# A change to a kernel

A Trainium2 kernel in raw Bass. Each change is traced through the code before it is run; then its result is given, and at the end why.

## The inputs

From the reference program:

~~~python
kernel_name = 'mk_recurrent_d2_jaxref_r4_f5de78'
~~~

The reference program's inputs, by name, type and shape:

~~~text
L0_attn_x: float32 [8, 512, 256]
L0_attn_w_qkv: float32 [768, 256]
L0_attn_w_swiglu: float32 [512, 256]
L0_attn_w_out: float32 [256, 256]
L0_ffn_router_w1: float32 [256, 128]
L0_ffn_router_w2: float32 [128, 16]
L0_ffn_w1: float32 [16, 256, 512]
L0_ffn_w2: float32 [16, 256, 512]
L0_ffn_w3: float32 [16, 512, 256]
L1_attn_ln_scale: float32 [256]
L1_attn_ln_bias: float32 [256]
L1_attn_wq: float32 [256, 256]
L1_attn_wk: float32 [256, 256]
L1_attn_wv: float32 [256, 256]
L1_ffn_Wr: float32 [256, 8]
L1_ffn_rb: float32 [8]
L1_ffn_W1: float32 [8, 256, 512]
L1_ffn_W2: float32 [8, 512, 256]
L1_ffn_W3: float32 [8, 256, 512]
L1_ffn_Ws1: float32 [256, 512]
L1_ffn_Ws2: float32 [512, 256]
L1_ffn_Ws3: float32 [256, 512]
~~~

## The kernel

This version passes the check below. Parts that the changes do not touch are left out, as marked.

~~~python
import numpy as np
import concourse.bass as bass
from concourse import mybir
from contextlib import ExitStack
F32 = mybir.dt.float32
F32R = mybir.dt.float32r
I32 = mybir.dt.int32
U32 = mybir.dt.uint32
ALU = mybir.AluOpType
ACT = mybir.ActivationFunctionType
AX = mybir.AxisListType
P = 128
NB, S, D = 8, 512, 256
NTOK = NB * S
T = S // P
DC = D // P
NT = NTOK // P
RH = 128
E0, FF, CAP = 16, 512, 64
FC = FF // P
E1, TOP = 8, 2
GS = 512
NG = (NTOK * TOP + E1 * (GS - 1)) // GS
NH, HD = 16, 16
QH = 4
NQ = NH // QH
ROW = D + 2
# ... lines 28 to 36 left out
def land(eng, k):
    eng.sem_inc(k.landed, 1)
class Steps:
    def __init__(self, eng, sem, per_turn, turn):
        self.eng, self.sem, self.per_turn, self.base, self.n = eng, sem, per_turn, turn * per_turn, 0
# ... lines 42 to 44 left out
    def wait(self, back=0):
# ... lines 46 to 48 left out
class Room:
    def __init__(self, nc, ctx, tag):
        self.nc, self.ctx, self.tag = nc, ctx, tag
    def sb(self, name, shape, dt=F32):
        return self.ctx.enter_context(self.nc.sbuf_tensor(self.tag + name, list(shape), dt))
    def banks(self, n):
        return [self.ctx.enter_context(self.nc.psum_tensor(f"{self.tag}bank{i}", [P, 512], F32)) for i in range(n)]
    def sem(self, name):
        return self.ctx.enter_context(self.nc.semaphore(self.tag + name))
# ... lines 58 to 70 left out
def layer0_mixer(nc, R, k, x_b, xn_b, s0_b, f_b, xs_g, none_rows, wqkv_d, wsw_d, wout_d, rw1_d, rw2_d):
    sb, sem = R.sb, R.sem
# ... lines 73 to 84 left out
    B = R.banks(8)
# ... lines 86 to 101 left out
        def _(sp):
            def load_weights():
                for buf, src in ((rw1, rw1_d), (wqkv, wqkv_d), (rw2, rw2_d), (wsw, wsw_d), (wout, wout_d)):
                    sp.dma_start(buf[:], src).then_inc(w_in, 16)
            def zero(c):
                sp.dma_start(at(f_b, c), k.zeros[:].rearrange("p (t d) -> p t d", d=D)).then_inc(zeroed, 16)
                each = -(-NG // NB)
                for i in range(each):
                    if not isinstance(c, int) or each * c + i < NG:
                        sp.dma_start(at(xs_g, each * c + i), k.pad[:]).then_inc(zeroed, 16)
            def turn(n, c):
                if n is not None:
                    sp.wait_ge(xn_done, n)
                    sp.dma_start(x[:], at(x_b, n)).then_inc(x_in, 16)
                if c is None:
                    load_weights()
                if c is not None:
                    sp.wait_ge(xn_out, (c + 1) * 16)
                    sp.wait_ge(s0_done, c)
                    sp.dma_start(xres[:], at(xn_b, c)).then_inc(xres_in, 16)
                    zero(c)
                if n is not None:
                    sp.wait_ge(xn_done, n + 1)
                    sp.dma_start(at(xn_b, n), xn[:]).then_inc(xn_out, 16)
                if c is not None:
                    sp.wait_ge(s0_done, c + 1)
                    sp.dma_start(at(s0_b, c), s0[:]).then_inc(s0_out, 16)
            sp.dma_start(none_rows, k.zeros[:].rearrange("p (t d) -> p t d", d=D)).then_inc(zeroed, 16)
            turns(sp, turn)
            sp.wait_ge(s0_out, NB * 16)
            sp.wait_ge(zeroed, (NB + NG + 1) * 16)
# ... lines 133 to 363 left out
def choose_tokens(nc, R, k):
    sb, sem = R.sb, R.sem
    BE = NB * E0
# ... lines 367 to 373 left out
    B = R.banks(3)
# ... lines 375 to 377 left out
        def _(pool):
            nc.gpsimd.iota(row0[:], pattern=[[0, 1]], base=0, channel_multiplier=1).then_inc(row0_done, 1)
        @block.tensor
        def _(pe):
            for t in range(T):
                ins = nc.tensor.transpose(B[0][:, t * P:(t + 1) * P], k.logits[:, t].rearrange("p b e -> p (b e)"), k.ident[:])
            ins.then_inc(lgT, 1)
            pe.wait_ge(listed, 1)
            nc.tensor.transpose(B[1][:, 0:P], rows[:].rearrange("p a c -> p (a c)"), k.ident[:])
            nc.tensor.transpose(B[2][:, 0:P], share[:].rearrange("p a c -> p (a c)"), k.ident[:]).then_inc(listedT, 1)
        @block.scalar
        def _(act):
            act.wait_ge(nm, 1)
            nc.scalar.activation(ex[:], B[0][:], ACT.Exp, bias=neg_max[:], accum_out=total[:]).then_inc(exp_done, 1)
# ... lines 392 to 432 left out
def layer0_experts(nc, R, k, xn_rows, f_rows, w1_d, w2_d, w3_d):
    sb, sem = R.sb, R.sem
    ST = NB * CAP // P
    YP = ST // 2
# ... lines 437 to 442 left out
    B = R.banks(8)
# ... lines 444 to 447 left out
        sem(n) for n in ("xT_ps", "x_hi", "x_lo", "w_hi", "w_lo", "up_ps", "sg_done", "h_done", "h_hi", "h_lo", "y_ps", "y_done")]
# ... lines 449 to 456 left out
        def _(sp):
            def load(e):
                for buf, src in zip(raw, (w1_d, w2_d, w3_d)):
                    sp.dma_start(buf[:], at(src, e)).then_inc(w_in, 16)
            load(0)
            with sp.Fori(1, E0) as e:
                sp.wait_ge(w_lo, 3 * e)
                load(e)
        @block.gpsimd
        def _(pool):
            def fetch(e):
                nc.gpsimd.tensor_copy(slot_a[:], col(k.slot_row, e)).then_inc(slot_a_set, 1)
                pool.wait_ge(slot_a_set, e + 1)
                land(pool, k)
                for t in range(ST):
                    nc.gpsimd.indirect_dma_start(xg[:, t, :], None, xn_rows, bass.IndirectOffsetOnAxis(slot_a[:, t:t + 1], 0)).then_inc(xg_in, 16)
            def turn(e, j, u, last):
                if not last:
                    pool.wait_ge(xT_ps, e + 1)
                    fetch(e + 1)
                pool.wait_ge(f_out, 16 * ST * e)
                land(pool, k)
                nc.gpsimd.tensor_copy(slot_b[:], col(k.slot_row, e)).then_inc(slot_b_set, 1)
                pool.wait_ge(slot_b_set, e + 1)
                pool.wait_ge(y_done, e + 1)
                land(pool, k)
                for t in range(ST):
                    nc.gpsimd.indirect_dma_start(f_rows, bass.IndirectOffsetOnAxis(slot_b[:, t:t + 1], 0), y[:, t, :], None,
                                                 compute_op=ALU.add).then_inc(f_out, 16)
            fetch(0)
            turns(pool, turn)
            pool.wait_ge(f_out, 16 * ST * E0)
        @block.tensor
        def _(pe):
            def transpose_x(e):
                pe.wait_ge(xg_in, 16 * ST * (e + 1))
                pe.wait_ge(x_lo, e)
                for c in range(DC):
                    for t in range(ST):
                        ins = nc.tensor.transpose(B[c][:, t * P:(t + 1) * P], xg[:, t, c * P:(c + 1) * P], k.ident[:])
                ins.then_inc(xT_ps, 1)
            def turn(e, j, u, last):
                pe.wait_ge(w_lo, 3 * (e + 1))
                pe.wait_ge(x_lo, e + 1)
                for f in range(FC):
                    gate, value = B[2 + 2 * (f % 2)], B[3 + 2 * (f % 2)]
                    pe.wait_ge(h_done, FC * e + max(f - 1, 0))
                    for bank, w in ((gate, w1), (value, w2)):
                        ins = product3(nc, bank[:, 0:S], w[u], xT, [((slice(None), c, slice(f * P, (f + 1) * P)), (slice(None), c)) for c in range(DC)])
                    ins.then_inc(up_ps, 1)
                if not last:
                    transpose_x(e + 1)
                pe.wait_ge(y_done, e)
                for t in range(ST):
                    for f in range(FC):
                        if t == 0:
                            pe.wait_ge(h_lo, FC * e + f + 1)
                        ins = product3(nc, B[6 + t // 2][:, (t % 2) * D:(t % 2 + 1) * D], hT, w3[u],
                                       [((slice(None), f, slice(t * P, (t + 1) * P)), (slice(None), f))], f == 0, f == FC - 1)
                    if t % 2 or t == ST - 1:
                        ins.then_inc(y_ps, 1)
            transpose_x(0)
            turns(pe, turn)
        @block.scalar
        def _(act):
            def high_w(e, u):
                act.wait_ge(w_in, 3 * 16 * (e + 1))
                for src, w in zip(raw, (w1, w2, w3)):
                    nc.scalar.activation(w[u][0][:], src[:], ACT.Copy).then_inc(w_hi, 1)
            def high_x(e):
                act.wait_ge(xT_ps, e + 1)
                act.wait_ge(up_ps, FC * e)
                for c in range(DC):
                    nc.scalar.activation(xT[0][:, c, :], B[c][:, 0:S], ACT.Copy).then_inc(x_hi, 1)
            def high_h(e, f):
                act.wait_ge(h_done, FC * e + f + 1)
                if f == 0:
                    act.wait_ge(y_ps, YP * e)
                nc.scalar.activation(hT[0][:, f, :], h[:, f % 2, :], ACT.Copy).then_inc(h_hi, 1)
            def turn(e, j, u, last):
                for f in range(FC):
                    act.wait_ge(up_ps, FC * e + f + 1)
                    nc.scalar.activation(sg[:, f % 2, :], B[2 + 2 * (f % 2)][:, 0:S], ACT.Silu).then_inc(sg_done, 1)
                    if f:
                        high_h(e, f - 1)
                high_h(e, FC - 1)
                if not last:
                    high_x(e + 1)
                    high_w(e + 1, 1 - u)
            high_w(0, 0)
            high_x(0)
            turns(act, turn)
# ... lines 549 to 584 left out
def layer1_prepare(nc, R, k, x_b, s0_b, f0_b, xn_b, v_b, fs_b, qk_d, w):
    sb, sem = R.sb, R.sem
# ... lines 587 to 597 left out
    B = R.banks(8)
# ... lines 599 to 603 left out
        sem(n) for n in ("g_done", "sg0_done", "x1_done", "veps_done", "rstd_done", "ra_done", "xn_done", "xa_done", "xas_done", "xall_done", "tr_ps", "tr_sb",
                         "lg_ps", "lg_sb", "v_set", "v_ps", "v_sb", "qk_ps", "hi_done", "lo_done", "up_ps", "sg_done", "h_done", "y_ps",
                         "y_sb", "dve1", "pool1", "half_set")]
# ... lines 607 to 613 left out
    with nc.Block() as block:
        @block.sync
        def _(sp):
# ... lines 617 to 621 left out
            LAST = NB - 1
# ... lines 623 to 649 left out
            sp.wait_ge(xn_out, 16 * NB)
            sp.wait_ge(v_out, 16 * NB)
            sp.wait_ge(fs_out, 16 * NB)
            for u in range(2):
                sp.wait_ge(part_out[u], 4 * 16 * NB)
        @block.tensor
        def _(pe):
            def transposed(src, waits, count):
                pe.wait_ge(*waits)
                pe.wait_ge(tr_sb, count)
                for ch in range(DC):
                    for t in range(T):
                        ins = nc.tensor.transpose(B[ch][:, t * P:(t + 1) * P], src[:, t, ch * P:(ch + 1) * P], k.ident[:])
                ins.then_inc(tr_ps, 1)
            def turn(n, c):
                if c is not None:
                    pe.wait_ge(w_in, 11 * 16)
                    pe.wait_ge(tr_sb, 2 * (c + 1))
                    pe.wait_ge(y_sb, 2 * c)
                    for t in range(T):
                        for ch in range(DC):
                            ins = nc.tensor.matmul(B[6][:, t * E1:(t + 1) * E1], xnT[:, ch, t * P:(t + 1) * P], wr[:, ch, :],
                                                   start=ch == 0, stop=ch == DC - 1)
                    ins.then_inc(lg_ps, 1)
                    pe.wait_ge(h_done, FC * c)
                    for i in range(2 * DC):
                        for ch in range(DC):
                            ins = nc.tensor.matmul(B[2 + i][:], (wq, wk)[i // DC][:, ch, (i % DC) * P:(i % DC + 1) * P], xaT[:, ch, :],
                                                   start=ch == 0, stop=ch == DC - 1)
                        ins.then_inc(qk_ps, 1)
                    for t in range(T):
                        if t == 1:
                            pe.wait_ge(lg_sb, c + 1)
                        if t >= 2:
                            pe.wait_ge(v_sb, T * c + t - 1)
                        for ch in range(DC):
                            ins = nc.tensor.matmul(B[7 - t % 2][:, 0:D], xaT[:, ch, t * P:(t + 1) * P], wv[:, ch, :],
                                                   start=ch == 0, stop=ch == DC - 1)
                        ins.then_inc(v_ps, 1)
                    for f in range(FC):
                        gate, value = B[2 + 2 * (f % 2)], B[3 + 2 * (f % 2)]
                        if f < 2:
                            pe.wait_ge(lo_done, 2 * DC * c + 2 * f + 2)
                        else:
                            pe.wait_ge(h_done, FC * c + f - 1)
                        for bank, wt in ((gate, ws3), (value, ws1)):
                            for ch in range(DC):
                                ins = nc.tensor.matmul(bank[:], wt[:, ch, f * P:(f + 1) * P], xnT[:, ch, :], start=ch == 0, stop=ch == DC - 1)
                        ins.then_inc(up_ps, 1)
                if n is not None:
                    transposed(xn, (xn_done, n + 1), 2 * n)
                    transposed(xa, (xa_done, n + 1), 2 * n + 1)
                if c is not None:
                    pe.wait_ge(h_done, FC * (c + 1))
                    pe.wait_ge(v_sb, T * (c + 1))
                    for t in range(T):
                        for f in range(FC):
                            ins = nc.tensor.matmul(B[6 + t // 2][:, (t % 2) * D:(t % 2 + 1) * D], hT[:, f, t * P:(t + 1) * P], ws2[:, f, :],
                                                   start=f == 0, stop=f == FC - 1)
                        if t % 2:
                            ins.then_inc(y_ps, 1)
            turns(pe, turn)
        @block.scalar
        def _(act):
            def turn(n, c):
                if c is not None:
                    for i in range(2 * DC):
                        act.wait_ge(qk_ps, 2 * DC * c + i + 1)
                        act.wait_ge(part_out[i % 2], 2 * 16 * (DC * c + i // 2))
                        nc.scalar.activation(hi[:, i % 2, :], B[2 + i][:], ACT.Copy).then_inc(hi_done, 1)
                if n is not None:
                    act.wait_ge(x_in, 3 * 16 * (n + 1))
                    act.wait_ge(sg0_done, n)
                    nc.scalar.activation(g[:], f0[:], ACT.Silu).then_inc(g_done, 1)
                if c is not None:
                    for f in range(FC):
                        act.wait_ge(up_ps, FC * c + f + 1)
                        act.wait_ge(h_done, FC * c + max(f - 1, 0))
                        nc.scalar.activation(sg[:, f % 2, :], B[2 + 2 * (f % 2)][:], ACT.Silu).then_inc(sg_done, 1)
                if n is not None:
                    act.wait_ge(tr_ps, 2 * n + 1)
                    if c is not None:
                        act.wait_ge(up_ps, FC * (c + 1))
                    for ch in range(DC):
                        ins = nc.scalar.activation(xnT[:, ch, :], B[ch][:], ACT.Copy)
                    ins.then_inc(tr_sb, 1)
                    act.wait_ge(w_in, 11 * 16)
                    act.wait_ge(tr_ps, 2 * n + 2)
                    for ch in range(DC):
                        ins = nc.scalar.activation(xaT[:, ch, :], B[ch][:], ACT.Identity, scale=lnw[:, ch:ch + 1], bias=lnb[:, ch:ch + 1])
                    ins.then_inc(tr_sb, 1)
            turns(act, turn)
        @block.gpsimd
        def _(pool):
            nc.gpsimd.memset(v[:, :, :, HD:2 * HD], 0.0).then_inc(v_set, 1)
            nc.gpsimd.memset(half[:], -0.5).then_inc(half_set, 1)
            pool.wait_ge(v_set, 1)
            nc.gpsimd.memset(v[:, :, :, HD:HD + 1], 1.0).then_inc(v_set, 1)
            pool.wait_ge(half_set, 1)
            def turn(n, c):
                if n is None:
                    return
                own = Steps(pool, pool1, 3, n)
                pool.wait_ge(veps_done, n + 1)
                pool.wait_ge(xn_done, n)
                nc.gpsimd.tensor_tensor(rstd[:], veps[:], half[:], ALU.pow).then_inc(rstd_done, 1)
                pool.wait_ge(rstd_done, n + 1)
                own.step(nc.gpsimd.tensor_tensor(small[:, 0, :], rstd[:], rstd[:], ALU.mult))
                own.wait()
                own.step(nc.gpsimd.tensor_tensor(small[:, 1, :], small[:, 0, :], mv[:, :, 1], ALU.mult))
                own.wait()
                land(pool, k)
                own.step(nc.gpsimd.tensor_scalar(small[:, 2, :], small[:, 1, :], LN1_EPS, None, ALU.add))
                own.wait()
                own.end()
                pool.wait_ge(xa_done, n)
                nc.gpsimd.tensor_tensor(ra[:], small[:, 2, :], half[:], ALU.pow).then_inc(ra_done, 1)
                pool.wait_ge(w_in, 11 * 16)
                pool.wait_ge(xa_done, n + 1)
                for t in range(T):
                    ins = nc.gpsimd.tensor_tensor(xas[:, t, :], xa[:, t, :], lnw_row[:], ALU.mult)
                ins.then_inc(xas_done, 1)
                pool.wait_ge(xas_done, n + 1)
                for t in range(T):
                    ins = nc.gpsimd.tensor_tensor(col(k.xa_all, n)[:, t, :], xas[:, t, :], lnb_row[:], ALU.add)
                ins.then_inc(xall_done, 1)
            turns(pool, turn)
        @block.vector
        def _(dve):
            def turn(n, c):
                if c is not None:
                    dve.wait_ge(lg_ps, c + 1)
                    nc.vector.tensor_copy(k.logits1[:, bass.ds(c, 1)].rearrange("p o t e -> p (o t e)"), B[6][:, 0:T * E1]).then_inc(lg_sb, 1)
                    for i in range(2 * DC):
                        dve.wait_ge(hi_done, 2 * DC * c + i + 1)
                        nc.vector.tensor_tensor(lo[:, i % 2, :], B[2 + i][:], hi[:, i % 2, :].bitcast(F32), ALU.subtract).then_inc(lo_done, 1)
                    dve.wait_ge(v_out, 16 * c)
                    for t in range(T):
                        dve.wait_ge(v_ps, T * c + t + 1)
                        nc.vector.tensor_copy(v[:, t, :, 0:HD], B[7 - t % 2][:, 0:D].rearrange("p (h d) -> p h d", d=HD)).then_inc(v_sb, 1)
                if n is not None:
                    own = Steps(dve, dve1, 2 * T, n)
                    x1 = col(k.x1_all, n)
                    dve.wait_ge(g_done, n + 1)
                    nc.vector.tensor_tensor(flat(g[:]), flat(g[:]), flat(s0[:]), ALU.mult).then_inc(sg0_done, 1)
                    dve.wait_ge(sg0_done, n + 1)
                    nc.vector.tensor_tensor(flat(x1), flat(g[:]), flat(x[:]), ALU.add).then_inc(x1_done, 1)
                    dve.wait_ge(x1_done, n + 1)
                    dve.wait_ge(ra_done, n)
                    normalise_stats(nc, own, k, x1, stats, mv)
                    own.wait()
                    own.end()
                    nc.vector.tensor_scalar(veps[:], mv[:, :, 1], LN_EPS, None, ALU.add).then_inc(veps_done, 1)
                def hidden(f):
                    dve.wait_ge(sg_done, FC * c + f + 1)
                    if f == 0:
                        dve.wait_ge(y_ps, 2 * c)
                    nc.vector.tensor_tensor(hT[:, f, :], B[3 + 2 * (f % 2)][:], sg[:, f % 2, :], ALU.mult).then_inc(h_done, 1)
                if c is not None:
                    hidden(0)
                    hidden(1)
                if n is not None:
                    dve.wait_ge(rstd_done, n + 1)
                    dve.wait_ge(xn_out, 16 * n)
                    dve.wait_ge(tr_ps, 2 * n)
                    for t in range(T):
                        ins = nc.vector.tensor_scalar(xn[:, t, :], x1[:, t, :], mv[:, t, 0:1], rstd[:, t:t + 1], ALU.subtract, ALU.mult)
                    ins.then_inc(xn_done, 1)
                    dve.wait_ge(xn_done, n + 1)
                    dve.wait_ge(ra_done, n + 1)
                    dve.wait_ge(xas_done, n)
                    for t in range(T):
                        ins = nc.vector.tensor_scalar(xa[:, t, :], xn[:, t, :], ra[:, t:t + 1], None, ALU.mult)
                    ins.then_inc(xa_done, 1)
                if c is not None:
                    hidden(2)
                    hidden(3)
                    for i in range(2):
                        dve.wait_ge(y_ps, 2 * c + i + 1)
                        if i == 0:
                            dve.wait_ge(fs_out, 16 * c)
                        nc.vector.tensor_copy(flat(fs[:, 2 * i:2 * i + 2, :]), B[6 + i][:]).then_inc(y_sb, 1)
            dve.wait_ge(v_set, 2)
            turns(dve, turn)
def layer1_attention(nc, R, k, qk_v, v_v, o_v, xn_b, xs_rows):
    sb, sem = R.sb, R.sem
    R4, M0 = 4 * HD, 96
    KR = M0 + 2
    qa = [sb(f"qa{i}", [P, QH, S], F32R) for i in range(NQ)]
    ka = [sb(f"ka{i}", [P, QH, S], F32R) for i in range(NQ)]
    va = [sb(f"va{i}", [P, T, QH * 2 * HD]) for i in range(NQ)]
    prob = [sb(f"prob{i}", [P, QH, 2, S]) for i in range(2)]
    neg_max = sb("neg_max", [P, 2, QH * T])
    mh, ml = sb("mh", [QH * T, P], F32R), sb("ml", [QH * T, P], F32R)
    oT, den, o = sb("oT", [P, S]), sb("den", [P, T * QH]), sb("o", [P, T, QH, HD])
    rows, slots = sb("rows", [P, T, ROW]), sb("slots", [P, TOP, T], U32)
    rows_in, rows_out, slots_set, weight_set = sem("rows_in"), sem("rows_out"), sem("slots_set"), sem("weight_set")
    B = R.banks(8)
    q_in = [sem(f"q_in{i}") for i in range(NQ)]
    m_in = [sem(f"m_in{i}") for i in range(NQ)]
    set_done, p1_ps, mx_done, mT_ps, mh_done, ml_done, s_ps, p_done, pv_ps, oT_sb, oT_ps, den_done, o_done, o_out = [
        sem(n) for n in ("set_done", "p1_ps", "mx_done", "mT_ps", "mh_done", "ml_done", "s_ps", "p_done", "pv_ps", "oT_sb", "oT_ps",
                         "den_done", "o_done", "o_out")]
    NU = 8
    def batches(eng, first, turn, last):
        first()
        for q in range(NQ):
            turn(0, q, True)
        with eng.Fori(1, NB - 1) as b:
            for q in range(NQ):
                turn(b, q, True)
        for q in range(NQ):
            turn(NB - 1, q, False)
        last()
    def before(b, q):
        if q:
            return b, q - 1
        return None if isinstance(b, int) and b == 0 else (b - 1, NQ - 1)
    def ahead(b, q, d, more):
        if q + d < NQ:
            return b, q + d
        return (b + 1, q + d - NQ) if more else None
    with nc.Block() as block:
        @block.sync
        def _(sp):
            def load(b, q):
                for r in range(4):
                    sp.dma_start(qa[q][r * HD:(r + 1) * HD].bitcast(F32), at(qk_v[r // 2][0][q], b)).then_inc(q_in[q], 16)
                    sp.dma_start(ka[q][r * HD:(r + 1) * HD].bitcast(F32), at(qk_v[r % 2][1][q], b)).then_inc(q_in[q], 16)
                sp.dma_start(va[q][:], at(v_v[q], b)).then_inc(q_in[q], 16)
            def max_rows(b, q):
                g = b * NQ + q
                sp.wait_ge(mh_done, g + 1)
                sp.dma_start(qa[q][M0:M0 + 1].bitcast(F32), mh[:].bitcast(F32)).then_inc(m_in[q], 16)
                sp.wait_ge(ml_done, g + 1)
                sp.dma_start(qa[q][M0 + 1:M0 + 2].bitcast(F32), ml[:].bitcast(F32)).then_inc(m_in[q], 16)
            def first():
                sp.wait_ge(set_done, 2)
                for q in range(NQ):
                    load(0, q)
                max_rows(0, 0)
            def store(b, q):
                sp.wait_ge(o_done, b * NQ + q + 1)
                with nc.allow_non_contiguous_dma(reason="four heads of each row"):
                    sp.dma_start(at(o_v[q], b), o[:].rearrange("p t h d -> p t (h d)")).then_inc(o_out, 16)
            def turn(b, q, more):
                one, prev = ahead(b, q, 1, more), before(b, q)
                if prev and (more or q == 0):
                    sp.wait_ge(pv_ps, 2 * (prev[0] * NQ + prev[1] + 1))
                    load(prev[0] + 1, prev[1])
                if one:
                    max_rows(*one)
                if prev:
                    store(*prev)
            batches(sp, first, turn, lambda: store(NB - 1, NQ - 1))
            sp.wait_ge(o_out, 16 * NB * NQ)
        @block.gpsimd
        def _(pool):
            for i in range(NQ):
                nc.gpsimd.memset(qa[i][64:M0].bitcast(F32), 0.0)
                nc.gpsimd.memset(ka[i][64:M0].bitcast(F32), 0.0)
                ins = nc.gpsimd.memset(ka[i][M0:KR].bitcast(F32), 1.0)
                if i == 0:
                    ins.then_inc(set_done, 1)
            ins.then_inc(set_done, 1)
            pool.wait_ge(set_done, 2)
            with pool.Fori(0, NB) as b:
                pool.dma_start(rows[:, :, 0:D], at(xn_b, b)).then_inc(rows_in, 16)
                nc.gpsimd.tensor_copy(slots[:], col(k.slot1, b)).then_inc(slots_set, 1)
                nc.gpsimd.tensor_copy(rows[:].bitcast(I32)[:, :, D], k.token[:].rearrange("p (b t) -> p b t", t=T)[:, bass.ds(b, 1)].rearrange("p o t -> p (o t)")).then_inc(slots_set, 1)
                for i in range(TOP):
                    nc.gpsimd.tensor_copy(rows[:, :, D + 1], k.weight[:, i, :].rearrange("p (b t) -> p b t", t=T)[:, bass.ds(b, 1)].rearrange("p o t -> p (o t)")).then_inc(weight_set, 1)
                    pool.wait_ge(weight_set, TOP * b + i + 1)
                    if i == 0:
                        pool.wait_ge(slots_set, 2 * (b + 1))
                        pool.wait_ge(rows_in, 16 * (b + 1))
                    land(pool, k)
                    for t in range(T):
                        nc.gpsimd.indirect_dma_start(xs_rows, bass.IndirectOffsetOnAxis(slots[:, i, t:t + 1], 0), rows[:, t, :], None).then_inc(rows_out, 16)
                    pool.wait_ge(rows_out, (TOP * b + i + 1) * T * 16)
                    land(pool, k)
        @block.tensor
        def _(pe):
            def scores1(g, q, h, t, wait):
                s = g * QH * T + h * T + t
                if wait:
                    pe.wait_ge(mx_done, s - 1)
                nc.tensor.matmul(B[t % 2][:], qa[q][0:M0, h, t * P:(t + 1) * P], ka[q][0:M0, h, :], start=True, stop=True).then_inc(p1_ps, 1)
            def half1(b, q, second, i):
                g = b * NQ + q
                if not second and i == 0:
                    pe.wait_ge(q_in[q], 9 * 16 * (b + 1))
                h = (2 if second else 0) + i // 2
                for t in (2 * (i % 2), 2 * (i % 2) + 1):
                    scores1(g, q, h, t, not (isinstance(g, int) and g == 0 and h == 0 and t < 2))
            def transpose_max(b, q):
                g = b * NQ + q
                pe.wait_ge(mx_done, QH * T * (g + 1))
                if not (isinstance(g, int) and g < 2):
                    pe.wait_ge(o_done, g - 2)
                nc.tensor.transpose(B[7][0:QH * T, 0:P], neg_max[:, q % 2, :], k.ident[:]).then_inc(mT_ps, 1)
            def weigh(b, q, jp):
                g = b * NQ + q
                if jp == 0:
                    pe.wait_ge(oT_sb, g)
                pe.wait_ge(p_done, NU * g + 4 * (jp + 1))
                for jj in range(2):
                    j = 2 * jp + jj
                    for h in range(QH):
                        rows = slice(32 * h, 32 * h + 32)
                        ins = nc.tensor.matmul(B[6][rows, :], va[q][:, j, rows], prob[jp][:, h, jj, :], start=j == 0, stop=j == T - 1,
                                               tile_position=(0, 32 * h))
                ins.then_inc(pv_ps, 1)
            def transpose_o(b, q, one):
                g = b * NQ + q
                pe.wait_ge(oT_sb, g + 1)
                if one:
                    pe.wait_ge(ml_done, g + 3)
                else:
                    pe.wait_ge(o_done, g)
                for t in range(T):
                    ins = nc.tensor.transpose(B[7][:, t * P:(t + 1) * P], oT[:, t * P:(t + 1) * P], k.ident[:])
                ins.then_inc(oT_ps, 1)
            def first():
                pe.wait_ge(set_done, 2)
                for i in range(4):
                    half1(0, 0, False, i)
                for i in range(4):
                    half1(0, 0, True, i)
                transpose_max(0, 0)
                for i in range(4):
                    half1(0, 1, False, i)
            def turn(b, q, more):
                g = b * NQ + q
                one, two, prev = ahead(b, q, 1, more), ahead(b, q, 2, more), before(b, q)
                pe.wait_ge(m_in[q], 2 * 16 * (b + 1))
                for u in range(NU):
                    jp, h = u // QH, u % QH
                    if prev or u > 1:
                        pe.wait_ge(p_done, NU * g + u - 1)
                    for jj in range(2):
                        j = 2 * jp + jj
                        ins = nc.tensor.matmul(B[2 + 2 * (u % 2) + jj][:], ka[q][0:KR, h, j * P:(j + 1) * P], qa[q][0:KR, h, :], start=True, stop=True)
                    ins.then_inc(s_ps, 1)
                    if u < 4 and one:
                        half1(*one, True, u)
                    if u >= 4 and two:
                        half1(*two, False, u - 4)
                    if u == 1 and prev:
                        weigh(*prev, 1)
                    if u == 4 and one:
                        transpose_max(*one)
                    if u == 5:
                        weigh(b, q, 0)
                        if prev:
                            transpose_o(*prev, one)
            def last():
                weigh(NB - 1, NQ - 1, 1)
                transpose_o(NB - 1, NQ - 1, None)
            batches(pe, first, turn, last)
        @block.scalar
        def _(act):
            def copy_o(b, q):
                g = b * NQ + q
                act.wait_ge(pv_ps, 2 * (g + 1))
                act.wait_ge(oT_ps, g)
                nc.scalar.activation(oT[:], B[6][:], ACT.Copy).then_inc(oT_sb, 1)
            def turn(b, q, more):
                g = b * NQ + q
                prev = before(b, q)
                for u in range(NU):
                    jp, h = u // QH, u % QH
                    act.wait_ge(s_ps, NU * g + u + 1)
                    if h == 0 and prev:
                        act.wait_ge(pv_ps, 2 * g + jp - 1)
                    for jj in range(2):
                        ins = nc.scalar.activation(prob[jp][:, h, jj, :], B[2 + 2 * (u % 2) + jj][:], ACT.Exp, scale=float(D) ** -0.5)
                    ins.then_inc(p_done, 1)
                    if u == 3 and prev:
                        copy_o(*prev)
            batches(act, lambda: None, turn, lambda: copy_o(NB - 1, NQ - 1))
        @block.vector
        def _(dve):
            def maxima(b, q, second, i):
                g = b * NQ + q
                h = (2 if second else 0) + i // 2
                for t in (2 * (i % 2), 2 * (i % 2) + 1):
                    s = g * QH * T + h * T + t
                    dve.wait_ge(p1_ps, s + 1)
                    nc.vector.tensor_reduce(neg_max[:, q % 2, h * T + t:h * T + t + 1], B[t % 2][:], AX.X, ALU.max, negate=True).then_inc(mx_done, 1)
            def split_max(b, q):
                g = b * NQ + q
                dve.wait_ge(mT_ps, g + 1)
                if not (isinstance(g, int) and g == 0):
                    pb = (b, q - 1) if q else (b - 1, NQ - 1)
                    dve.wait_ge(m_in[pb[1]], 2 * 16 * (pb[0] + 1))
                nc.vector.tensor_copy(mh[:], B[7][0:QH * T, 0:P]).then_inc(mh_done, 1)
                dve.wait_ge(mh_done, g + 1)
                nc.vector.tensor_tensor(ml[:], B[7][0:QH * T, 0:P], mh[:].bitcast(F32), ALU.subtract).then_inc(ml_done, 1)
            def first():
                for i in range(4):
                    maxima(0, 0, False, i)
                for i in range(4):
                    maxima(0, 0, True, i)
                split_max(0, 0)
                for i in range(4):
                    maxima(0, 1, False, i)
            def divide(b, q):
                g = b * NQ + q
                dve.wait_ge(oT_ps, g + 1)
                v = B[7][:].rearrange("p (t h d) -> p (t h) d", t=T, h=QH)
                nc.vector.reciprocal(den[:], v[:, :, HD]).then_inc(den_done, 1)
                dve.wait_ge(den_done, g + 1)
                dve.wait_ge(o_out, 16 * g)
                nc.vector.tensor_tensor(o[:].rearrange("p t h d -> p (t h) d"), v[:, :, 0:HD],
                                        den[:].unsqueeze(2).broadcast_to([P, T * QH, HD]), ALU.mult).then_inc(o_done, 1)
            def turn(b, q, more):
                one, two, prev = ahead(b, q, 1, more), ahead(b, q, 2, more), before(b, q)
                if one:
                    for i in range(4):
                        maxima(*one, True, i)
                if two:
                    maxima(*two, False, 0)
                if one:
                    split_max(*one)
                if two:
                    maxima(*two, False, 1)
                if prev:
                    divide(*prev)
                if two:
                    maxima(*two, False, 2)
                    maxima(*two, False, 3)
            batches(dve, first, turn, lambda: divide(NB - 1, NQ - 1))
def layer1_route(nc, R, k, rb_row):
    sb, sem = R.sb, R.sem
    assert TOP == 2
    row, scaled, biased = sb("row", [P, E1]), sb("scaled", [P, NT, E1]), sb("biased", [P, NT, E1])
    best, place = sb("best", [P, NT, 8]), sb("place", [P, NT, 8], U32)
    number, numberf = sb("number", [P, E1], I32), sb("numberf", [P, E1])
    group, groupf = sb("group", [P, NG], I32), sb("groupf", [P, NG])
    chosen = sb("chosen", [P, NT, TOP])
    hot = [sb(f"hot{i}", [P, NT, E1]) for i in range(TOP)]
    tmp, both, strict = sb("tmp", [P, NT, E1]), sb("both", [P, NT, E1]), sb("strict", [P, P])
    lg, ex, top, total = sb("lg", [P, TOP, NT]), sb("ex", [P, TOP, NT]), sb("top", [P, NT]), sb("total", [P, NT])
    run = [sb(f"run{i}", [P, NT, E1]) for i in range(2)]
    tile_total = sb("tile_total", [P, NT, E1])
    cnt, cnti, ng, ones8, upto, base = sb("cnt", [P, E1]), sb("cnti", [P, E1], I32), sb("ng", [P, E1]), sb("ones8", [P, E1]), sb("upto", [P, E1]), sb("base", [P, E1])
    past, owner, ownerf, slot = sb("past", [P, NG, E1]), sb("owner", [P, NG]), sb("ownerf", [P, NG]), sb("slot", [P, NT])
    B = R.banks(2)
    made, rb_in, exp_in, exp_done, counted, ranks, own_sem = [sem(n) for n in ("made", "rb_in", "exp_in", "exp_done", "counted", "ranks", "dve")]
    def over(ap, shape, axis):
        return ap.unsqueeze(axis).broadcast_to(shape)
    with nc.Block() as block:
        @block.sync
        def _(sp):
            sp.dma_start(row[:], rb_row).then_inc(rb_in, 16)
        @block.gpsimd
        def _(pool):
            nc.gpsimd.iota(number[:], pattern=[[1, E1]], base=0, channel_multiplier=0).then_inc(made, 1)
            nc.gpsimd.iota(group[:], pattern=[[1, NG]], base=0, channel_multiplier=0).then_inc(made, 1)
            nc.gpsimd.tensor_tensor(strict[:], k.upper[:], k.ident[:], ALU.subtract).then_inc(made, 1)
        @block.tensor
        def _(pe):
            pe.wait_ge(counted, 1)
            flat = both[:].rearrange("p n e -> p (n e)")
            nc.tensor.matmul(B[0][:, 0:NT * E1], strict[:], flat, start=True, stop=True)
            nc.tensor.matmul(B[1][:, 0:NT * E1], k.ones[:], flat, start=True, stop=True).then_inc(ranks, 1)
        @block.scalar
        def _(act):
            act.wait_ge(exp_in, 1)
            nc.scalar.activation(ex[:], lg[:], ACT.Exp).then_inc(exp_done, 1)
        @block.vector
        def _(dve):
            own = Steps(dve, own_sem, 0, 0)
            def do(ins):
                own.step(ins)
                own.wait()
            v = nc.vector
            dve.wait_ge(made, 3)
            dve.wait_ge(rb_in, 16)
            own.step(v.tensor_copy(numberf[:], number[:]))
            own.step(v.tensor_copy(groupf[:], group[:]))
            own.step(v.memset(ones8[:], 1.0))
            do(v.tensor_scalar(scaled[:], k.logits1[:].rearrange("p b t e -> p (b t) e"), float(D) ** -0.5, None, ALU.mult))
            do(v.tensor_tensor(biased[:], scaled[:], over(row[:], [P, NT, E1], 1), ALU.add))
            for n in range(NT):
                own.step(v.max(best[:, n, :], biased[:, n, :]))
            for n in range(NT):
                own.wait(NT - 1)
                own.step(v.max_index(place[:, n, :], best[:, n, :], biased[:, n, :]))
            own.wait()
            do(v.tensor_copy(chosen[:], place[:, :, 0:TOP]))
            for i in range(TOP):
                own.step(v.tensor_tensor(hot[i][:], over(numberf[:], [P, NT, E1], 1), over(chosen[:, :, i], [P, NT, E1], 2), ALU.is_equal))
            own.wait()
            v.tensor_tensor(both[:], hot[0][:], hot[1][:], ALU.add).then_inc(counted, 1)
            for i in range(TOP):
                do(v.tensor_tensor(tmp[:], hot[i][:], scaled[:], ALU.mult))
                do(v.tensor_reduce(lg[:, i, :], tmp[:], AX.X, ALU.add))
            do(v.tensor_tensor(top[:], lg[:, 0, :], lg[:, 1, :], ALU.max))
            for i in range(TOP):
                ins = v.tensor_tensor(lg[:, i, :], lg[:, i, :], top[:], ALU.subtract)
            ins.then_inc(exp_in, 1)
            dve.wait_ge(exp_done, 1)
            do(v.tensor_tensor(total[:], ex[:, 0, :], ex[:, 1, :], ALU.add))
            do(v.reciprocal(top[:], total[:]))
            for i in range(TOP):
                own.step(v.tensor_tensor(k.weight[:, i, :], ex[:, i, :], top[:], ALU.mult))
            dve.wait_ge(ranks, 1)
            do(v.tensor_copy(tile_total[:].rearrange("p n e -> p (n e)"), B[1][:, 0:NT * E1]))
            src, step, turn = tile_total, 1, 0
            while step < NT:
                dst = run[turn % 2]
                own.step(v.tensor_copy(dst[:, 0:step, :], src[:, 0:step, :]))
                do(v.tensor_tensor(dst[:, step:, :], src[:, step:, :], src[:, 0:NT - step, :], ALU.add))
                src, step, turn = dst, 2 * step, turn + 1
            do(v.tensor_scalar(cnt[:], src[:, NT - 1, :], float(GS - 1), None, ALU.add))
            do(v.tensor_copy(cnti[:], cnt[:]))
            do(v.tensor_scalar(cnti[:], cnti[:], GS.bit_length() - 1, None, ALU.arith_shift_right))
            do(v.tensor_copy(ng[:], cnti[:]))
            do(v.tensor_tensor_scan(upto[:], ones8[:], ng[:], 0.0, ALU.mult, ALU.add))
            do(v.tensor_tensor(base[:], upto[:], ng[:], ALU.subtract))
            do(v.tensor_tensor(past[:], over(upto[:], [P, NG, E1], 1), over(groupf[:], [P, NG, E1], 2), ALU.is_le))
            do(v.tensor_reduce(owner[:], past[:], AX.X, ALU.add))
            do(v.tensor_scalar(ownerf[:], owner[:], float(E1 - 1), None, ALU.min))
            own.step(v.tensor_copy(k.owner[:], ownerf[:]))
            do(v.tensor_scalar(base[:], base[:], float(GS), None, ALU.mult))
            do(v.tensor_tensor(tmp[:], src[:], tile_total[:], ALU.subtract))
            do(v.tensor_tensor(tmp[:].rearrange("p n e -> p (n e)"), B[0][:, 0:NT * E1], tmp[:].rearrange("p n e -> p (n e)"), ALU.add))
            do(v.tensor_tensor(tmp[:], tmp[:], over(base[:], [P, NT, E1], 1), ALU.add))
            for i in range(TOP):
                do(v.tensor_tensor(hot[i][:], hot[i][:], tmp[:], ALU.mult))
                do(v.tensor_reduce(slot[:], hot[i][:], AX.X, ALU.add))
                do(v.tensor_copy(k.slot1[:, :, i, :], slot[:].rearrange("p (b t) -> p b t", t=T)))
def layer1_experts(nc, R, k, xs_g, f_rows, w1_d, w2_d, w3_d):
    sb, sem = R.sb, R.sem
    GT = GS // P
    YP = (GT + 1) // 2
    raw = [sb(f"raw{i}", s) for i, s in enumerate(([P, DC, FF], [P, DC, FF], [P, FC, D]))]
    w1, w3, w2 = [[[sb(f"{n}{u}{part}", s, F32R) for part in ("hi", "lo")] for u in range(2)] for n, s in (("w1", [P, DC, FF]), ("w3", [P, DC, FF]), ("w2", [P, FC, D]))]
    xT, hT = [[sb(n + part, s, F32R) for part in ("hi", "lo")] for n, s in (("xT", [P, DC, GS]), ("hT", [P, FC, GS]))]
    h = sb("h", [P, 2, GS])
    xg, sg, y = sb("xg", [P, GT, ROW]), sb("sg", [P, 2, GS]), sb("y", [P, GT, D])
    B = R.banks(8)
    w_in = sem("w_in")
    token, weight = [sb(f"token{u}", [P, GT], U32) for u in range(2)], [sb(f"weight{u}", [P, GT]) for u in range(2)]
    xg_in, f_out, marks_set = sem("xg_in"), sem("f_out"), sem("marks_set")
    xT_ps, x_hi, x_lo, w_hi, w_lo, up_ps, sg_done, h_done, h_hi, h_lo, y_ps, y_done = [
        sem(n) for n in ("xT_ps", "x_hi", "x_lo", "w_hi", "w_lo", "up_ps", "sg_done", "h_done", "h_hi", "h_lo", "y_ps", "y_done")]
    PAIRS = (NG - 2) // 2
    def turns(eng, turn):
        with eng.Fori(0, PAIRS) as j:
            for u in range(2):
                turn(2 * j + u, j, u)
        for g in range(2 * PAIRS, NG):
            turn(g, g // 2, g % 2)
    def is_last(g, n=1):
        return isinstance(g, int) and g + n >= NG
    with nc.Block() as block:
        @block.sync
        def _(sp):
            def load_weights(g):
                e = sp.value_load(k.owner[0:1, bass.ds(g, 1)], min_val=0, max_val=E1 - 1)
                for buf, src in zip(raw, (w3_d, w1_d, w2_d)):
                    sp.dma_start(buf[:], at(src, e)).then_inc(w_in, 16)
            sp.dma_start(xg[:], at(xs_g, 0)).then_inc(xg_in, 16)
            load_weights(0)
            def turn(g, j, u):
                if not is_last(g):
                    sp.wait_ge(xT_ps, g + 1)
                    sp.wait_ge(marks_set, g + 1)
                    sp.dma_start(xg[:], at(xs_g, g + 1)).then_inc(xg_in, 16)
                    sp.wait_ge(w_lo, 3 * (g + 1))
                    load_weights(g + 1)
            turns(sp, turn)
        @block.gpsimd
        def _(pool):
            def marks(g, u):
                pool.wait_ge(xg_in, 16 * (g + 1))
                land(pool, k)
                nc.gpsimd.tensor_copy(token[u][:], xg[:].bitcast(U32)[:, :, D])
                nc.gpsimd.tensor_copy(weight[u][:], xg[:, :, D + 1]).then_inc(marks_set, 1)
            def turn(g, j, u):
                pool.wait_ge(f_out, 16 * GT * g)
                if not is_last(g):
                    marks(g + 1, 1 - u)
                pool.wait_ge(marks_set, g + 1)
                pool.wait_ge(y_done, g + 1)
                land(pool, k)
                for t in range(GT):
                    nc.gpsimd.indirect_dma_start(f_rows, bass.IndirectOffsetOnAxis(token[u][:, t:t + 1], 0), y[:, t, :], None,
                                                 compute_op=ALU.add).then_inc(f_out, 16)
            marks(0, 0)
            turns(pool, turn)
            pool.wait_ge(f_out, 16 * GT * NG)
        @block.tensor
        def _(pe):
            def transpose_x(g):
                pe.wait_ge(xg_in, 16 * (g + 1))
                pe.wait_ge(x_lo, g)
                for c in range(DC):
                    for t in range(GT):
                        ins = nc.tensor.transpose(B[c][:, t * P:(t + 1) * P], xg[:, t, c * P:(c + 1) * P], k.ident[:])
                ins.then_inc(xT_ps, 1)
            def turn(g, j, u):
                pe.wait_ge(w_lo, 3 * (g + 1))
                pe.wait_ge(x_lo, g + 1)
                for f in range(FC):
                    gate, value = B[2 + 2 * (f % 2)], B[3 + 2 * (f % 2)]
                    pe.wait_ge(h_done, FC * g + max(f - 1, 0))
                    for bank, w in ((gate, w3), (value, w1)):
                        ins = product3(nc, bank[:, 0:GS], w[u], xT, [((slice(None), c, slice(f * P, (f + 1) * P)), (slice(None), c)) for c in range(DC)])
                    ins.then_inc(up_ps, 1)
                if not is_last(g):
                    transpose_x(g + 1)
                pe.wait_ge(y_done, g)
                for t in range(GT):
                    for f in range(FC):
                        if t == 0:
                            pe.wait_ge(h_lo, FC * g + f + 1)
                        ins = product3(nc, B[6 + t // 2][:, (t % 2) * D:(t % 2 + 1) * D], hT, w2[u],
                                       [((slice(None), f, slice(t * P, (t + 1) * P)), (slice(None), f))], f == 0, f == FC - 1)
                    if t % 2 or t == GT - 1:
                        ins.then_inc(y_ps, 1)
            transpose_x(0)
            turns(pe, turn)
        @block.scalar
        def _(act):
            def high_w(g, u):
                act.wait_ge(w_in, 3 * 16 * (g + 1))
                for src, w in zip(raw, (w3, w1, w2)):
                    nc.scalar.activation(w[u][0][:], src[:], ACT.Copy).then_inc(w_hi, 1)
            def high_x(g):
                act.wait_ge(xT_ps, g + 1)
                act.wait_ge(up_ps, FC * g)
                for c in range(DC):
                    nc.scalar.activation(xT[0][:, c, :], B[c][:, 0:GS], ACT.Copy).then_inc(x_hi, 1)
            def high_h(g, f):
                act.wait_ge(h_done, FC * g + f + 1)
                if f == 0:
                    act.wait_ge(y_ps, YP * g)
                nc.scalar.activation(hT[0][:, f, :], h[:, f % 2, :], ACT.Copy).then_inc(h_hi, 1)
            def turn(g, j, u):
                for f in range(FC):
                    act.wait_ge(up_ps, FC * g + f + 1)
                    nc.scalar.activation(sg[:, f % 2, :], B[2 + 2 * (f % 2)][:, 0:GS], ACT.Silu).then_inc(sg_done, 1)
                    if f:
                        high_h(g, f - 1)
                high_h(g, FC - 1)
                if not is_last(g):
                    high_x(g + 1)
                    high_w(g + 1, 1 - u)
            high_w(0, 0)
            high_x(0)
            turns(act, turn)
# ... lines 1305 to 1341 left out
    sb, sem = R.sb, R.sem
# ... lines 1343 to 1352 left out
        def _(sp):
            for u in range(2):
                sp.dma_start(fs[u][:], at(fs_b, u)).then_inc(in_[u], 16)
                sp.dma_start(ao[u][:], at(at_b, u)).then_inc(in_[u], 16)
            def turn(b, u, more):
                sp.wait_ge(y_done, b + 1)
                sp.dma_start(at(out_b, b), y[u][:]).then_inc(y_out[u], 16)
                if more:
                    sp.dma_start(fs[u][:], at(fs_b, b + 2)).then_inc(in_[u], 16)
                    sp.dma_start(ao[u][:], at(at_b, b + 2)).then_inc(in_[u], 16)
            with sp.Fori(0, NB // 2 - 1) as j:
                for u in range(2):
                    turn(2 * j + u, u, True)
            for u in range(2):
                turn(NB - 2 + u, u, False)
            for u in range(2):
                sp.wait_ge(y_out[u], 16 * NB // 2)
        @block.scalar
        def _(act):
            with act.Fori(0, NB // 2) as j:
                for u in range(2):
                    act.wait_ge(in_[u], 2 * 16 * (j + 1))
                    act.wait_ge(s2_done, 2 * j)
                    nc.scalar.activation(g[u][:], fs[u][:], ACT.Silu).then_inc(g_done, 1)
        @block.vector
        def _(dve):
            with dve.Fori(0, NB // 2) as j:
                for u in range(2):
                    b = 2 * j + u
                    dve.wait_ge(in_[u], 2 * 16 * (j + 1))
                    nc.vector.tensor_tensor(flat(s1[u][:]), flat(ao[u][:]), flat(col(k.xa_all, b)), ALU.add).then_inc(s1_done, 1)
                    dve.wait_ge(s1_done, b + 1)
                    dve.wait_ge(g_done, b + 1)
                    nc.vector.tensor_tensor(flat(s2[u][:]), flat(s1[u][:]), flat(g[u][:]), ALU.mult).then_inc(s2_done, 1)
                    dve.wait_ge(s2_done, b + 1)
                    dve.wait_ge(y_out[u], 16 * j)
                    nc.vector.tensor_tensor(flat(y[u][:]), flat(s2[u][:]), flat(col(k.x1_all, b)), ALU.add).then_inc(y_done, 1)
# ... lines 1390 to 1404 left out
        def _(pool):
            nc.gpsimd.memset(k.zeros[:], 0.0).then_inc(made, 1)
            nc.gpsimd.memset(k.ones[:], 1.0).then_inc(made, 1)
            nc.gpsimd.memset(k.ident[:], 0.0).then_inc(made, 1)
            pool.wait_ge(made, 3)
            nc.gpsimd.affine_select(out=k.ident[:], in_=k.ident[:], compare_op=ALU.not_equal, fill=1.0,
                                    base=0, pattern=[[-1, P]], channel_multiplier=1).then_inc(made, 1)
            nc.gpsimd.affine_select(out=k.upper[:], in_=k.ones[:], compare_op=ALU.is_ge, fill=0.0,
                                    base=0, pattern=[[1, P]], channel_multiplier=-1).then_inc(made, 1)
            nc.gpsimd.iota(k.token[:], pattern=[[P, NT]], base=0, channel_multiplier=1).then_inc(made, 1)
            nc.gpsimd.memset(k.pad[:], 0.0).then_inc(made, 1)
            pool.wait_ge(made, 7)
            nc.gpsimd.iota(k.pad[:].bitcast(I32)[:, :, D:D + 1], pattern=[[P, T], [0, 1]], base=NTOK, channel_multiplier=1).then_inc(made, 1)
            pool.wait_ge(made, 8)
def build(nc, a, out, phases=9):
    def scratch(name, shape, dt=F32):
        return nc.dram_tensor(name, list(shape), dt).ap()
# ... lines 1422 to 1448 left out
        weights.update(lnw=lnw.rearrange("(c p) -> p c", p=P), lnb=lnb.rearrange("(c p) -> p c", p=P),
                       lnw_row=lnw.partition_broadcast(P), lnb_row=lnb.partition_broadcast(P))
# ... lines 1451 to 1471 left out
_NAMES = ["x", "w_qkv", "w_swiglu", "w_out", "router_w1", "router_w2", "w1", "w2", "w3", "ln_scale", "ln_bias", "wq", "wk", "wv",
# ... lines 1473 to 1479 left out
def kernel(**inputs):
# ... lines 1481 to 1484 left out
    a = {n: nc.dram_tensor("in_" + n, v.shape, mybir.dt.from_np(v.dtype), kind="ExternalInput").ap() for n, v in arrays.items()}
    out = nc.dram_tensor("out", (NB, S, D), F32, kind="ExternalOutput").ap()
# ... lines 1487 to 1490 left out
~~~

## The check

Each version is built for the chip and then run in the instruction-level simulator with its race detector on. The run must end, and the outputs must be finite and agree with the reference within bounds. A version can fail by a data race, a semaphore race, a deadlock, NaN or inf, wrong values, a read of memory that it has not written, or a refusal by the build. The simulator fills memory that was never written with NaN and refuses most reads of bytes that still belong to an earlier tile. The race detector takes semaphore waits and drains, with what follows from them, as order. Queue order serves between TensorE's matmuls and transposes, except in the row-tile case below; on another engine it does not order a compute instruction's write after an earlier compute instruction's read, whatever the distance. It also counts as data races, when nothing orders them, two engines on one PSUM bank and 32-partition quadrant, reads included; two matmuls from different row tiles of one tiling mode into one bank and quadrant; and two Pool instructions in which different Q7 cores both read or both write the same 16 partitions, the cores being counted from each operand's start partition. A wait on an engine's compute instruction covers its earlier compute instructions. Most reads of SBUF or PSUM bytes last written under another tensor's name are refused, padding included.

## Change 1, to the kernel above

~~~diff
--- before.py
+++ after.py
@@ -884,7 +884,6 @@
                 sp.wait_ge(ml_done, g + 1)
                 sp.dma_start(qa[q][M0 + 1:M0 + 2].bitcast(F32), ml[:].bitcast(F32)).then_inc(m_in[q], 16)
             def first():
-                sp.wait_ge(set_done, 2)
                 for q in range(NQ):
                     load(0, q)
                 max_rows(0, 0)
@@ -906,13 +905,8 @@
         @block.gpsimd
         def _(pool):
             for i in range(NQ):
-                nc.gpsimd.memset(qa[i][64:M0].bitcast(F32), 0.0)
-                nc.gpsimd.memset(ka[i][64:M0].bitcast(F32), 0.0)
-                ins = nc.gpsimd.memset(ka[i][M0:KR].bitcast(F32), 1.0)
-                if i == 0:
-                    ins.then_inc(set_done, 1)
+                ins = nc.gpsimd.memset(qa[i][R4:M0].bitcast(F32), 0.0)
             ins.then_inc(set_done, 1)
-            pool.wait_ge(set_done, 2)
             with pool.Fori(0, NB) as b:
                 pool.dma_start(rows[:, :, 0:D], at(xn_b, b)).then_inc(rows_in, 16)
                 nc.gpsimd.tensor_copy(slots[:], col(k.slot1, b)).then_inc(slots_set, 1)
@@ -1030,6 +1024,10 @@
             batches(act, lambda: None, turn, lambda: copy_o(NB - 1, NQ - 1))
         @block.vector
         def _(dve):
+            for i in range(NQ):
+                nc.vector.memset(ka[i][R4:M0].bitcast(F32), 0.0)
+                ins = nc.vector.memset(ka[i][M0:KR].bitcast(F32), 1.0)
+            ins.then_inc(set_done, 1)
             def maxima(b, q, second, i):
                 g = b * NQ + q
                 h = (2 if second else 0) + i // 2
~~~

### Trace

1. The hunks, all in `layer1_attention`.
- Hunk 1 removes `sp.wait_ge(set_done, 2)` from the sync queue's `first()`. It touches `set_done` and the first loads into `qa`, `ka` and `va`.
- Hunk 2 leaves GpSimd only `memset(qa[i][R4:M0], 0.0)` for four tiles with one `set_done` increment. It removes the `ka` memsets, the `i == 0` increment and `pool.wait_ge(set_done, 2)`.
- Hunk 3 puts `memset(ka[i][R4:M0], 0.0)` and `memset(ka[i][M0:KR], 1.0)` on VectorE, with one `set_done` increment on the last.

2. Ranges. `R4 = 4 * HD` = 64, `M0` = 96 and `KR` = 98, so `[R4:M0]` is partitions 64 to 95, the same as the old `64:M0`. `[M0:KR]` is partitions 96 and 97. Each tile is `[P, 4, 512]`, and the values written are unchanged.

3. Does the sync queue, without its wait, write bytes that a memset writes? `load` writes `qa[q][r * HD:(r + 1) * HD]` and the same rows of `ka[q]`. For r = 0 that is partitions 0 to 15, and for r = 3 it is 48 to 63. `va[q]` has no memset. `max_rows` writes `qa[q][96:97]` and `qa[q][97:98]`, while the `qa` memset ends at partition 95. No DMA writes `ka` above 63. All these writes are disjoint from the memsets. The Trainium skill, "SBUF — State Buffer", states that DMA ports and engine ports are separate, so the overlap in time costs nothing.

4. What else did that wait order? It tied the loads to GpSimd's first instructions in this block only. The order against the previous phase's stores to `qk_v` and `v_v` comes from the block boundary and `sp.wait_ge(v_out, 16 * NB)` and `sp.wait_ge(part_out[u], ...)` on the same queue. `build` is partly left out, and the diff does not touch it.

5. Counting `set_done`. Before: GpSimd gave +1 at i = 0 and +1 at the end, total 2. After: GpSimd gives +1 on the `qa[3]` memset and VectorE +1 on the `ka[3][96:98]` memset, total 2. The one remaining wait is `pe.wait_ge(set_done, 2)` in TensorE's `first()`. Can different increments meet it? The value 2 is the full total and needs both, in either order. No wait for 1 exists, so the wait is unambiguous.

6. Who writes what TensorE reads? `scores1` reads `qa[q][0:M0]` and `ka[q][0:M0]`. Rows 0 to 63 are covered by `pe.wait_ge(q_in[q], 9 * 16 * (b + 1))`: 144 for b = 0, 576 for b = 3, 1152 for b = 7, nine DMAs per load. Rows 64 to 95 are covered by `set_done` reaching 2, since a wait on an engine's compute instruction covers its earlier compute instructions: four memsets on GpSimd, eight on VectorE. The second pass reads `ka[q][0:KR]` and `qa[q][0:KR]`. `ka` rows 96 and 97 come from the VectorE memsets under that same wait, and `qa` rows 96 and 97 come from `max_rows` under `m_in[q]` at 32 * (b + 1). Every read row has a writer under its own name.

7. GpSimd without `pool.wait_ge(set_done, 2)`. Do the memsets clash with the instructions after them? The Trainium skill, "GPSIMD Engine Reference", warns that consecutive Pool instructions are no barrier between Q7 cores. Counted from the start partition 64, core 0 writes partitions 64 to 79 and core 1 writes 80 to 95. The following copies write `slots` and `rows` from partition 0, where cores 4 and 5 serve those partitions. Different cores therefore write the same partition numbers with no wait between, but in different tensors and different bytes. If the detector's rule goes by bytes, there is no conflict. If it goes by partition group alone, trip b = 0 has an unordered pair: the memset of `qa[3]` and `tensor_copy(slots[:], ...)`, both writes.

8. That reading needs a test. The check's wording is "two Pool instructions in which different Q7 cores both read or both write the same 16 partitions", and it names no bytes. Two cores both reading the same bytes would not be an ordinary race, so a rule that includes reads is about the partition group, not the data. The old code fits this: its memsets starting at 64 all use cores 0 and 1 on 64 to 95, the one at 96 uses core 0 on 96 and 97, so they agree among themselves. The only wait stood exactly before the first copy starting at partition 0, which shares no bytes with them. Now the memset of `qa[3][64:96]` (core 0 on 64 to 79) is followed by `pool.dma_start` and then the `slots` copy (core 4 on 64 to 79) with no wait or drain. The first `pool.wait_ge(weight_set, ...)` comes after three such copies. The conditional of step 7 resolves to a conflict.

9. VectorE. The memsets write SBUF as F32, starting at partitions 64 and 96, and have no inputs. Their neighbour `maxima` reads `B[t % 2]` and writes `neg_max`, sharing nothing. VectorE waits on nothing before its increment, so no cycle forms.

10. Weighing. Counts, coverage, values and operands hold. The fault is the unordered Pool pair of step 8, present on every schedule at the start of the attention block. The forecast is a data race, with the residual doubt being whether the rule also needs overlapping bytes.

Verdict before the run: it fails with a data race (chance of passing: 17 in 100).

### Result

The version failed with a data race.

~~~text
RaceCondition: Serialization hazard (Pool instruction with Q7 core 0 writing SBUF partitions 64-79 then Pool instruction with Q7 core 4 writing SBUF partitions 64-79): the earlier instruction is Pool instruction #417 and engine Pool is only synchronized with Pool instructions through #413 when the current instruction issues; two Q7 cores both reading, or both writing, the same 16 SBUF partitions at the same time can corrupt data and hang the Pool engine (seen on trn2 hardware). Make the Pool engine wait for the earlier instruction's completion before it issues the current one.
Earlier instruction:
I-3489 :  PL Memset out=[dt.float32@a1_qa3_set+131072:[[2048, 32], [1, 2048]]] mode=Const constant=0  update:S[a1_set_done]++1
Current instruction:
I-3500 :  PL TensorCopy out=[dt.uint32@a1_slots_set:[[8, 128], [1, 8]]] in=[dt.uint32@c_slot1_set:R[Pool_tmp_3505][[64, 128], [1, 8]]]  update:S[a1_slots_set]++1
~~~

## Trying a fix

Step 8 found this. I-3489 (Pool instruction #417) is the `qa[3]` memset, Q7 core 0 on partitions 64-79; I-3500 is the first `slots` copy, core 4 there; Pool is synchronised only through #413. The deleted `pool.wait_ge(set_done, 2)` must return; the total 2 requires I-3489's increment.

~~~diff
--- before.py
+++ after.py
@@ -908,4 +908,5 @@
                 ins = nc.gpsimd.memset(qa[i][R4:M0].bitcast(F32), 0.0)
             ins.then_inc(set_done, 1)
+            pool.wait_ge(set_done, 2)
             with pool.Fori(0, NB) as b:
                 pool.dma_start(rows[:, :, 0:D], at(xn_b, b)).then_inc(rows_in, 16)
~~~

Reaching 2 needs GpSimd's increment on the `qa[3]` memset, so all four memsets finish before any `slots` or `rows` copy issues. The other increment comes from VectorE, which waits for nothing before its memsets, so no cycle forms. The counts stay at 2. The remaining doubt is a second fault hidden by the first, such as the early loads; their rows 0 to 63 miss the memsets, so the risk looks small. Chance of passing: 93 in 100.

The patched version passed the check.

The run confirms that the restored wait cures the fault; the patched version was not run on a chip. It adds more order than needed: the value 2 also holds GpSimd's first DMA and copies until VectorE's eight memsets are done. The split of the memsets and the sync queue's removed wait stay. So the deleted wait itself did not have to return: a semaphore of GpSimd's own on the `qa[3]` memset, waited on by GpSimd and by TensorE, with TensorE's wait on `set_done` lowered to 1, would order the pair without VectorE.

## Why change 1 failed

The rule is in the check: two Pool instructions in which different Q7 cores both write the same 16 partitions need order between them, with cores counted from each operand's start partition. In the passing kernel `pool.wait_ge(set_done, 2)` stood between the memsets and the loop and protected them. The message reports corruption and hangs on trn2 hardware, and the Trainium skill, "GPSIMD Engine Reference", confirms that consecutive Pool instructions are no barrier between cores.

The trace in hindsight. The forecast was right, and step 8 decided it: it named the pair of instructions, the two cores and the partitions that the message reports. The counts in steps 5 and 6 hold. The result settles the doubt in steps 7 and 10: the rule needs no shared bytes, since `a1_qa3_set` and `a1_slots_set` are different tensors. Step 4 rested on the block boundary and on `build`, partly left out. Step 8 leaned partly on the old code's layout, but the check's wording carried it. The trace named no second fault, and the patched version showed none.

To carry over. When a GpSimd wait is removed or moved, or Pool instructions are moved across it, compare the start partitions of the Pool instructions before and after it. If different Q7 cores then both write (or both read) the same 16 partitions, the pair needs a wait or a drain that cannot pass before the earlier Pool instruction has finished, even across different tensors.
